# A change to a kernel

A Trainium2 kernel in raw Bass. Each change is traced through the code before it is run; then its result is given, and at the end why.

## The inputs

The reference program's inputs, by name, type and shape:

~~~text
x: float32 [16, 128, 144]
cond_1152: float32 [16, 144]
L0_cond_W_qkv: float32 [144, 432]
L0_cond_b_qkv: float32 [432]
L0_cond_W_proj: float32 [144, 144]
L0_cond_b_proj: float32 [144]
L0_cond_W_fc1: float32 [144, 576]
L0_cond_b_fc1: float32 [576]
L0_cond_W_fc2: float32 [576, 144]
L0_cond_b_fc2: float32 [144]
L0_cond_W_ada: float32 [144, 864]
L0_cond_b_ada: float32 [864]
L1_cond_g1: float32 [1]
L1_cond_g2: float32 [1]
L1_cond_qkv_w: float32 [432, 144]
L1_cond_qkv_b: float32 [432]
L1_cond_qg: float32 [1]
L1_cond_kg: float32 [1]
L1_cond_proj_w: float32 [144, 144]
L1_cond_proj_b: float32 [144]
L1_cond_fc1_w: float32 [576, 144]
L1_cond_fc1_b: float32 [576]
L1_cond_fc2_w: float32 [144, 576]
L1_cond_fc2_b: float32 [144]
L1_cond_ada_w: float32 [864, 144]
L1_cond_ada_b: float32 [864]
L2_cond_ln1_w: float32 [144]
L2_cond_ln1_b: float32 [144]
L2_cond_wq: float32 [144, 144]
L2_cond_wk: float32 [144, 144]
L2_cond_wv: float32 [144, 144]
L2_cond_wo: float32 [144, 144]
L2_cond_wo_b: float32 [144]
L2_cond_ln2_w: float32 [144]
L2_cond_ln2_b: float32 [144]
L2_cond_fc1_w: float32 [144, 576]
L2_cond_fc1_b: float32 [576]
L2_cond_fc2_w: float32 [576, 144]
L2_cond_fc2_b: float32 [144]
L2_cond_ada_w: float32 [144, 864]
L2_cond_ada_b: float32 [864]
L3_cond_w_qkv: float32 [144, 432]
L3_cond_b_qkv: float32 [432]
L3_cond_w_proj: float32 [144, 144]
L3_cond_b_proj: float32 [144]
L3_cond_qn_g: float32 [9]
L3_cond_qn_b: float32 [9]
L3_cond_kn_g: float32 [9]
L3_cond_kn_b: float32 [9]
L3_cond_w1: float32 [144, 576]
L3_cond_b1: float32 [576]
L3_cond_w2: float32 [576, 144]
L3_cond_b2: float32 [144]
L3_cond_w_ada: float32 [144, 864]
L3_cond_b_ada: float32 [864]
~~~

## The kernel

This version passes the check below. Parts that the changes do not touch are left out, as marked.

~~~python
from contextlib import ExitStack
import concourse.bass as bass
from concourse import mybir
F32 = mybir.dt.float32
BF16 = mybir.dt.bfloat16
I32 = mybir.dt.int32
ALU = mybir.AluOpType
ACT = mybir.ActivationFunctionType
AX_X = mybir.AxisListType.X
L = 4
B, T, C = 16, 128, 144
H = 16
D = C // H
P = 128
CR = C - P
KB = CR + 1
KS = 6 * CR + 3
FF = 4 * C
FC = (FF + P - 1) // P
FL = FF - (FC - 1) * P
PAIRS = B // 2
QKV, FC1, PROJ, ADA = 0, 3 * C, 3 * C + FF, 4 * C + FF
SCOLS = PROJ
WCOLS = ADA
ACOLS = 6 * C
SHIFT, SCALE, GATE = 0, C, 2 * C
SW = D + 1
NSLOT = 6
MROW = NSLOT * SW
HW = 64
GRP = 4
NG = H // GRP
VW = 32
HEAD_ORDER = [8 * (g // 2) + 2 * a + g % 2 for g in range(NG) for a in range(GRP)]
LN_EPS = (1e-6, None, 1e-5, 1e-6)
QK_EPS = 1e-5
TINY = 1e-24
MAGIC = float(0x5F3759DF)
KEY_FILL, QUERY_FILL, VALUE_FILL, FC2_FILL = (2, 0), (2, 0), 2, 2
START_FILL = 12
NORMED = (False, True, False, True)
Q_STEPS = {1: 14, 3: 16}
def build(nc, x_in, cT, wcat, wlast, masks, w2cat, aff, qkaff, ident, out):
    scratch = nc.dram_tensor("mod_scratch", (B, L, ACOLS), F32, kind="Internal").ap()
    ctx = ExitStack()
    with ctx:
        def sb(name, shape, dt=F32):
            return ctx.enter_context(nc.sbuf_tensor(name, shape, dt))
        def sem(name):
            return ctx.enter_context(nc.semaphore(name))
# ... lines 51 to 87 left out
        oT = sb("oT", [P, NG, T])
# ... lines 89 to 105 left out
        h2B = sb("h2B", [KS, 2, 2 * T], BF16)
        gT = sb("gT", [P, 2, FC, 2 * T])
        gated2 = sb("gated2", [P, 2, C])
        ada_a = sb("ada_a", [P, ACOLS])
# ... lines 110 to 118 left out
        bank = [ctx.enter_context(nc.psum_tensor(f"bank{i}", [P, 512], F32)) for i in range(8)]
# ... lines 120 to 122 left out
        set_ones, set_idb, silu_done, ada_mm, ada_sc, ada_b1, ada_mod, ada_gate, mod_out, set_qk = (
            sem(n) for n in ("set_ones", "set_idb", "silu_done", "ada_mm", "ada_sc", "ada_b1", "ada_mod",
                             "ada_gate", "mod_out", "set_qk"))
        hT_pe, qkv_pe, tk_pe, tq_pe, s_pe, mT_pe, st_pe, av_pe, ob_pe, oT_pe, proj_pe = (
            sem(n) for n in ("hT_pe", "qkv_pe", "tk_pe", "tq_pe", "s_pe", "mT_pe", "st_pe", "av_pe",
                             "ob_pe", "oT_pe", "proj_pe"))
        hs_mul, hs_rdy, hT_sb, x1_rdy, x2_rdy, rem_rdy, x3_rdy, slots_rdy, v_sb, kT_sb, qT_sb = (
            sem(n) for n in ("hs_mul", "hs_rdy", "hT_sb", "x1_rdy", "x2_rdy", "rem_rdy", "x3_rdy",
                             "slots_rdy", "v_sb", "kT_sb", "qT_sb"))
        mx_rdy, m_step, m_rdy, mT_sb, m_rows, e_rdy, ot_sb, rsum_rdy, o_rdy, oT_sb, gate_rdy, x_att = (
            sem(n) for n in ("mx_rdy", "m_step", "m_rdy", "mT_sb", "m_rows", "e_rdy", "ot_sb", "rsum_rdy",
                             "o_rdy", "oT_sb", "gate_rdy", "x_att"))
        qkv_sb, q_mid, q_gain, q_rdy = (sem(n) for n in ("qkv_sb", "q_mid", "q_gain", "q_rdy"))
        ld_ws, ws_step, ws_rdy, bs_step, bs_rdy, bs2_step, bs2_rdy = (
            sem(n) for n in ("ld_ws", "ws_step", "ws_rdy", "bs_step", "bs_rdy", "bs2_step", "bs2_rdy"))
        q_step = {l: sem(f"q_step{l}") for l in range(L) if NORMED[l]}
        h2T_pe, fc1_pe, fc2_pe, h2T_sb, gelu_rdy, gate2_rdy, x_mlp, hs2_mul, hs2_rdy = (
            sem(n) for n in ("h2T_pe", "fc1_pe", "fc2_pe", "h2T_sb", "gelu_rdy", "gate2_rdy", "x_mlp",
                             "hs2_mul", "hs2_rdy"))
        ln_mv, ln_sq, ln_sum = ([sem(f"{n}{k + 1}") for k in range(2)]
                                       for n in ("ln_mv", "ln_sq", "ln_sum"))
        ln1_var, ln1_rstd, xn1_rdy, ln2_var, ln2_rstd, xn2_rdy, out_done = (
            sem(n) for n in ("ln1_var", "ln1_rstd", "xn1_rdy", "ln2_var", "ln2_rstd", "xn2_rdy", "out_done"))
        def ge(eng, s, value):
            if isinstance(value, int) and value <= 0:
                return
            assert isinstance(value, int) or value.min_val > 0
            eng.wait_ge(s, value)
        def upto(l, b, per=1):
            return (b + (16 * l + 1)) * per
        def upto_p(l, j, per=1):
            return (j + (PAIRS * l + 1)) * per
        def upto_n(l, b, per=1):
            return (b + (16 * (l // 2) + 1)) * per
        def lags(l, behind=0):
            d = int(NORMED[l])
            return dict(ahead=-behind, qkv=behind, split=d + behind, score=1 + d + behind, prob=2 + d + behind,
                        out=3 + d + behind)
        def attention(eng, l, slot, behind=0):
            lag = lags(l, behind)
            first = lag["out"] + 1 + (lag["out"] + 1) % 2
            start = min(0, lag["ahead"])
            if l == 0:
                first += 2
            def plain(s):
                slot(l, s, lambda k: s - lag[k] if 0 <= s - lag[k] < B else None)
            for s in range(start, first):
                plain(s)
            end = B - 2 * behind
            with eng.Fori(first // 2, end // 2) as i:
                for u in range(2):
                    slot(l, first + u, lambda k, u=u: 2 * i + (u - lag[k]))
            for s in range(end, B + lag["out"]):
                plain(s)
        def mlp(eng, l, slot):
            def plain(j):
                slot(l, j, lambda k: j - k if 0 <= j - k < PAIRS else None)
            for j in (-2, -1, 0, 1):
                plain(j)
            with eng.Fori(1, PAIRS // 2 - 1) as i:
                for u in range(2):
                    slot(l, 2 + u, lambda k, u=u: 2 * i + (u - k))
            for j in (PAIRS - 2, PAIRS - 1, PAIRS):
                plain(j)
        def head(g, a):
            return HEAD_ORDER[GRP * g + a]
        def last(l, s, lag):
            return 0 <= s - 1 - lag < B
        def load_mod(eng, l, half):
            eng.dma_start((mod1, mod2)[half][:],
                          scratch[:, l, half * 3 * C:(half + 1) * 3 * C].partition_broadcast(P)
                          ).then_inc((ld_mod1, ld_mod2)[half], 16)
        def load_w(eng, l):
            eng.dma_start(wa[:, l % 2, :], wcat[l, 0:P, 0:WCOLS]).then_inc(ld_w[l % 2], 16)
            eng.dma_start(wb[:, l % 2, :], wcat[l, P:P + KB, PROJ:PROJ + C]).then_inc(ld_w[l % 2], 16)
            eng.dma_start(w2[:, l % 2], w2cat[l]).then_inc(ld_w[l % 2], 16)
        def load_ws(eng, l):
            ge(eng, ws_rdy, l)
            eng.dma_start(ws_raw[:], wlast[l]).then_inc(ld_ws, 16)
        block = ctx.enter_context(nc.Block())
        @block.sync
        def _(sp):
            sp.dma_start(c_a[:], cT[0:P, :]).then_inc(ld_const, 16)
            sp.dma_start(c_b[:], cT[P:C, :]).then_inc(ld_const, 16)
            sp.dma_start(idf[:], ident).then_inc(ld_const, 16)
            sp.dma_start(aff_sb[:], aff.partition_broadcast(B)).then_inc(ld_aff, 16)
            sp.dma_start(part_mask[:], masks).then_inc(ld_aff, 16)
            for l in range(L):
                if l:
                    sp.wait_ge(ada_mm, l)
                sp.dma_start(ada_a[:], wcat[l, 0:P, ADA:]).then_inc(ld_ada, 16)
                sp.dma_start(ada_b[:], wcat[l, P:P + KB, ADA:]).then_inc(ld_ada, 16)
                if l == 0:
                    for q in range(4):
                        sp.dma_start(x[:, 4 * q:4 * q + 4, :],
                                     x_in[4 * q:4 * q + 4].rearrange("b t c -> t b c")).then_inc(ld_x, 16)
                    sp.dma_start(qk_g[:], qkaff[:, 0, :].partition_broadcast(P)).then_inc(ld_aff, 16)
                    sp.dma_start(qk_b[:], qkaff[1, 1, :].partition_broadcast(P)).then_inc(ld_aff, 16)
                    load_ws(sp, 0)
                    load_w(sp, 0)
            sp.wait_ge(ada_mod, 2 * L)
            sp.wait_ge(ada_gate, L)
            sp.dma_start(scratch, m_sb[:]).then_inc(mod_out, 16)
            sp.wait_ge(mod_out, 16)
            load_mod(sp, 0, 0)
            load_mod(sp, 0, 1)
            load_w(sp, 1)
            load_ws(sp, 1)
            def slot(l, s, at):
                n = at("prob")
                if n is None:
                    return
                par = (s - lags(l)["prob"]) % 2
                sp.wait_ge(mT_sb, upto(l, n))
                for half in range(2):
                    sp.dma_start(qT[HW * half + MROW:HW * half + MROW + 3, par],
                                 mT[24 * half:24 * half + 24, par, :]).then_inc(m_rows, 16)
            for l in range(L):
                attention(sp, l, slot)
            for q in range(PAIRS):
                sp.wait_ge(x_mlp, upto_p(L - 1, q))
                sp.dma_start(out[2 * q:2 * q + 2].rearrange("b t c -> t b c"), x[:, 2 * q:2 * q + 2, :]
                             ).then_inc(out_done, 16)
            sp.wait_ge(out_done, 16 * PAIRS)
        @block.tensor
        def _(pe):
# ... lines 249 to 266 left out
            def keep_clock(b, count):
                for _ in range(count):
                    pe.matmul(bank[b][:], idb[:], busy[:], start=True, stop=True)
            def slot(l, s, at):
# ... lines 271 to 275 left out
                def qkv_read(n):
                    pe.wait_ge(qkv_sb, upto(l, n))
                    if not NORMED[l]:
                        pe.wait_ge(rem_rdy, upto(l, n))
                def key_scores(n, par, half):
                    ge(pe, e_rdy, upto(l, n, 4) - 4 + 2 * half)
                    keep_clock(6, KEY_FILL[half])
                    if half == 0:
                        pe.wait_ge(m_rows, upto(l, n, 32))
                    for a in range(GRP):
                        for odd in range(2):
                            r = slice(HW * odd, HW * odd + MROW + 3)
                            mm = pe.matmul(bank[6 + odd][:, a * T:(a + 1) * T], kT[r, par, GRP * half + a, :],
                                           qT[r, par, GRP * half + a, :], start=True, stop=True)
                            if a == GRP - 1:
                                mm.then_inc(st_pe, 1)
# ... lines 292 to 304 left out
                def values(n, par, g):
                    if g == 0:
# ... lines 307 to 309 left out
                        else:
                            pe.wait_ge(ot_sb, upto(l, n - 1))
                        keep_clock(3, VALUE_FILL)
                    pe.wait_ge(e_rdy, upto(l, n, 4) - 3 + g)
                    for a in range(GRP):
                        h = head(g, a)
                        mm = pe.matmul(bank[3][VW * a:VW * (a + 1), g * T:(g + 1) * T], v[:, par, h, :],
                                       e[:, g * GRP + a, :], start=True, stop=True, tile_position=(0, VW * a))
                    mm.then_inc(av_pe, 1)
                if s == 1:
                    keep_clock(7, START_FILL)
# ... lines 321 to 330 left out
                if nq is not None:
                    pe.wait_ge(bs_rdy, upto(l, nq))
                    if last(l, s, lag["out"]):
                        pe.wait_ge(oT_sb, upto(l, no - 1))
                    elif last(l, s, 0):
                        pe.wait_ge(hT_sb, upto(l, nq - 1))
                    par = s % 2
                    pe.transpose(bank[0][:, 0:P], hs[:, par, 0:P], idf[:])
                    pe.transpose(bank0b[0:KS, 2 * P:3 * P], bs[:, par, :], idb[:]).then_inc(hT_pe, 1)
                if no is not None:
                    values(no, (s - lag["out"]) % 2, 2)
                    values(no, (s - lag["out"]) % 2, 3)
                if np_ is not None:
                    if last(l, s, lag["out"]):
                        pe.wait_ge(gate_rdy, upto(l, no - 1))
                    elif last(l, s, lag["prob"]):
                        pe.wait_ge(mT_sb, upto(l, np_ - 1))
                    pe.wait_ge(m_rdy, upto(l, np_))
                    pe.transpose(bank2b[:, 0:P], m3[:, pp, :], idb[:]).then_inc(mT_pe, 1)
                if ns is not None:
                    if last(l, s, lag["prob"]):
                        pe.wait_ge(ot_sb, upto(l, ns + (lag["score"] - lag["prob"] - 1)))
                    elif last(l, s, lag["score"]):
                        pe.wait_ge(kT_sb, upto(l, ns - 1))
                    for i in range(H // 2):
                        tr = pe.transpose(bank3b[:, i * P:(i + 1) * P],
                                          stack[:, ps, H + 2 * i:H + 2 * i + 2, :], idb[:])
                    tr.then_inc(tk_pe, 1)
                if no is not None:
                    pe.wait_ge(ot_sb, upto(l, no))
                    if np_ is not None:
                        pe.wait_ge(mT_sb, upto(l, np_))
                    else:
                        pe.wait_ge(gate_rdy, upto(l, no - 1))
                    for g in range(NG):
                        tr = pe.transpose(bank[2][:, g * P:(g + 1) * P], oT[:, g, :], idf[:])
                    tr.then_inc(ob_pe, 1)
                if nq is not None:
                    if s == 0:
                        pe.wait_ge(ld_w[w], 48 * (l // 2 + 1))
                        pe.wait_ge(ws_rdy, l + 1)
                        if l:
                            pe.wait_ge(gate2_rdy, upto_p(l - 1, PAIRS - 1))
                    pe.wait_ge(hT_sb, upto(l, nq))
                    if ns is not None:
                        pe.wait_ge(qT_sb, upto(l, ns))
                    elif last(l, s, 0):
                        qkv_read(nq - 1)
                    pe.matmul(bank[1][:, 0:3 * C], hA[:], wa[:, w, QKV:QKV + 3 * C], start=True, stop=False)
                    pe.matmul(bank[1][:, 0:3 * C], hB[:], ws[:, w, QKV:QKV + 3 * C], start=False, stop=True
                              ).then_inc(qkv_pe, 1)
                if ns is not None:
                    query_scores(ns, ps, 0)
                if no is not None:
                    pe.wait_ge(o_rdy, upto(l, no))
                    if nq is not None:
                        pe.wait_ge(hT_sb, upto(l, nq))
                    else:
                        pe.wait_ge(oT_sb, upto(l, no - 1))
                    pe.transpose(bank[0][:, 0:P], o[:, 0:P], idf[:])
                    pe.transpose(bank[0][0:KB, P:2 * P], o[:, P:C + 1], idf[:]).then_inc(oT_pe, 1)
                if np_ is not None:
                    key_scores(np_, pp, 0)
                if ns is not None:
                    query_scores(ns, ps, 1)
                if no is not None:
                    pe.wait_ge(oT_sb, upto(l, no))
                    pe.matmul(bank[2][:, 0:C], otA[:], wa[:, w, PROJ:PROJ + C], start=True, stop=False)
                    pe.matmul(bank[2][:, 0:C], otB[:], wb[:, w, :], start=False, stop=True
                              ).then_inc(proj_pe, 1)
                if np_ is not None:
                    values(np_, pp, 0)
                    values(np_, pp, 1)
                    key_scores(np_, pp, 1)
            def mlp_slot(l, j, at):
                w = l % 2
                n = at(0)
                if n is not None:
                    par = j % 2
                    pe.wait_ge(bs2_rdy, upto_p(l, n))
                    if j == 0:
                        pe.wait_ge(oT_sb, upto(l, B - 1))
                    else:
                        pe.wait_ge(h2T_sb, upto_p(l, n - 1, 2))
                    for u in range(2):
                        pe.transpose(bank[0][:, u * P:(u + 1) * P], hs2[:, par, u, 0:P], idf[:])
                    for u in range(2):
                        tr = pe.transpose(bank0b[0:KS, (4 + u) * P:(5 + u) * P], bs2[:, par, u, :], idb[:])
                    tr.then_inc(h2T_pe, 1)
                n = at(1)
                if n is not None:
                    par = (j - 1) % 2
                    if j > 1:
                        pe.wait_ge(gate2_rdy, upto_p(l, n - 1))
                    keep_clock(1, FC2_FILL)
                    pe.wait_ge(gelu_rdy, upto_p(l, n, 3))
                    for u in range(2):
                        for c in range(FC):
                            k = P if c < FC - 1 else FL + 1
                            mm = pe.matmul(bank[1][:, u * C:(u + 1) * C], gT[0:k, par, c, u * T:(u + 1) * T],
                                           w2[0:k, w, c, :], start=(c == 0), stop=(c == FC - 1))
                    mm.then_inc(fc2_pe, 1)
                n = at(0)
                if n is not None:
                    par = j % 2
                    pe.wait_ge(h2T_sb, upto_p(l, n, 2))
                    if j == 0:
                        pe.wait_ge(gate_rdy, upto(l, B - 1))
                        pe.wait_ge(mx_rdy, upto(l, B - 1, 4))
                    for c in range(FC):
                        m = P if c < FC - 1 else FL
                        dst = bank[2 + 3 * par + c // 2][0:m, (c % 2) * 2 * T:(c % 2 + 1) * 2 * T]
                        cols = slice(FC1 + c * P, FC1 + c * P + m)
                        pe.matmul(dst, wa[:, w, cols], h2A[:, par, :], start=True, stop=False)
                        cols = slice(FC1 + c * P, FC1 + c * P + m)
                        mm = pe.matmul(dst, ws[:, w, cols], h2B[:, par, :], start=False, stop=True)
                        if c % 2 or c == FC - 1:
                            mm.then_inc(fc1_pe, 1)
            for l in range(L):
                attention(pe, l, slot)
                mlp(pe, l, mlp_slot)
        @block.scalar
        def _(act):
            act.wait_ge(ld_const, 48)
            act.wait_ge(set_ones, 1)
            act.activation(s_a[:], c_a[:], ACT.Silu).then_inc(silu_done, 1)
            act.activation(s_b[0:CR, :], c_b[:], ACT.Silu).then_inc(silu_done, 1)
            gates = m_sb[:].rearrange("b l (h k c) -> b l h k c", h=2, k=3)
            for l in range(L):
                act.wait_ge(ada_mm, l + 1)
                for half in range(2):
                    i = act.activation(gates[:, l, half, 2, :], bank[half][0:B, GATE:GATE + C],
                                       ACT.Tanh if l == 1 else ACT.Copy)
                i.then_inc(ada_gate, 1)
            def slot(l, s, at):
                lag = lags(l)
                n = at("qkv")
                if n is not None:
                    act.wait_ge(hT_pe, upto(l, n))
                    ge(act, qkv_pe, upto(l, n - 1))
                    act.copy(hA[:], bank[0][:, 0:P])
                    act.copy(hB[:], bank[0][0:KS, P:P + P // 2].bitcast(BF16)).then_inc(hT_sb, 1)
                n = at("prob")
                if n is not None:
                    par = (s - lag["prob"]) % 2
                    act.wait_ge(mT_pe, upto(l, n))
                    ge(act, m_rows, upto(l, n - 2, 32))
                    act.copy(mT[:, par, :], bank[2][0:48, 0:P // 2].bitcast(BF16)).then_inc(mT_sb, 1)
                n = at("score")
                if n is not None:
                    par = (s - lag["score"]) % 2
                    act.wait_ge(tk_pe, upto(l, n))
                    ge(act, st_pe, upto(l, n - 2, 4))
                    act.copy(kT[:, par], bank[3][:].bitcast(BF16)).then_inc(kT_sb, 1)
                    act.wait_ge(qkv_sb, upto(l, n))
                    ge(act, av_pe, upto(l, n - 2, 4))
                    act.copy(v[:, par, :, 0:D],
                             qkv[:, par, 2 * C:3 * C].rearrange("p (h d) -> p h d", d=D)).then_inc(v_sb, 1)
                def first_part():
# ... lines 490 to 493 left out
                    if NORMED[l]:
                        act.wait_ge(q_rdy, upto_n(l, n))
                        src = qy[:, par, :]
                    else:
                        act.wait_ge(qkv_pe, upto(l, n))
                        src = bank[1][:, 0:2 * C]
                    ge(act, tq_pe, upto(l, n - 2))
                    ge(act, tk_pe, upto(l, n - 2))
                    act.copy(stack[:, par, :, 0:D], src.rearrange("p (h d) -> p h d", d=D)).then_inc(x1_rdy, 1)
                def copy_qkv():
                    n = at("qkv")
                    if n is not None:
                        act.wait_ge(qkv_pe, upto(l, n))
                        if s >= 2:
                            act.wait_ge(v_sb, upto(l, n - 2))
                            if NORMED[l]:
                                act.wait_ge(q_mid, upto_n(l, n - 2))
                        cols = slice(0 if NORMED[l] else 2 * C, 3 * C)
                        act.copy(qkv[:, s % 2, cols], bank[1][:, cols]).then_inc(qkv_sb, 1)
                if NORMED[l]:
                    first_part()
                    copy_qkv()
                else:
                    copy_qkv()
                    first_part()
                def exps(groups):
                    n = at("prob")
                    if n is None:
                        return
                    for g in groups:
                        act.wait_ge(st_pe, upto(l, n, 4) - 3 + g)
                        ge(act, av_pe, upto(l, n - 1, 4) - 3 + g)
                        act.activation(e[:, g * GRP:(g + 1) * GRP, :], bank[6 + g % 2][:], ACT.Exp,
                                       scale=float(D) ** -0.5).then_inc(e_rdy, 1)
                n = at("out")
                if n is not None:
                    act.wait_ge(oT_pe, upto(l, n))
                    ge(act, proj_pe, upto(l, n - 1))
                    act.copy(otA[:], bank[0][:, 0:P])
                    act.copy(otB[:], bank[0][0:KB, P:2 * P]).then_inc(oT_sb, 1)
                exps((0,))
                n = at("split")
                if n is not None:
                    par = (s - lag["split"]) % 2
                    act.wait_ge(rem_rdy, upto(l, n))
                    act.copy(stack[:, par, :, 3 * SW:3 * SW + D],
                             rem[:, par, :].rearrange("p (h d) -> p h d", d=D)).then_inc(x2_rdy, 1)
                exps((1,))
                exps((2, 3))
                n = at("prob")
                if n is not None:
                    act.wait_ge(av_pe, upto(l, n, 4))
                    ge(act, ob_pe, upto(l, n - 1))
                    act.copy(oT[:], bank[3][:]).then_inc(ot_sb, 1)
            def mlp_slot(l, j, at):
                n = at(0)
                if n is None:
                    return
                par = j % 2
                act.wait_ge(h2T_pe, upto_p(l, n))
                ge(act, fc1_pe, upto_p(l, n - 2, 3))
                act.copy(h2A[:, par, :], bank[0][:, 0:2 * P]).then_inc(h2T_sb, 1)
                act.copy(h2B[:, par, :], bank[0][0:KS, 2 * P:3 * P].bitcast(BF16)).then_inc(h2T_sb, 1)
                ge(act, fc2_pe, upto_p(l, n - 2))
                for k in range(3):
                    act.wait_ge(fc1_pe, upto_p(l, n, 3) - 2 + k)
                    m = P if k < 2 else FL
                    cs = slice(2 * k, min(2 * k + 2, FC))
                    width = 4 * T if k < 2 else 2 * T
                    act.activation(gT[0:m, par, cs, :], bank[2 + 3 * par + k][0:m, 0:width],
                                   ACT.Gelu_apprx_tanh if l < 2 else ACT.Gelu).then_inc(gelu_rdy, 1)
            for l in range(L):
                attention(act, l, slot)
                if l + 1 < L:
                    act.wait_ge(gate_rdy, upto(l, B - 1))
                    load_mod(act, l + 1, 0)
                    if l:
                        load_ws(act, l + 1)
                mlp(act, l, mlp_slot)
                if l + 1 < L:
                    act.wait_ge(gate2_rdy, upto_p(l, PAIRS - 1))
                    load_mod(act, l + 1, 1)
                    if l + 2 < L:
                        load_w(act, l + 2)
        @block.vector
        def _(dve):
            dve.memset(s_b[:], 1.0).then_inc(set_ones, 1)
            dve.memset(zeros[:], 0.0)
            dve.memset(m3[:], 0.0)
            dve.memset(busy[:], 1.0)
            dve.memset(half_neg[:], -0.5).then_inc(set_ones, 1)
            dve.memset(stack[:], 0.0).then_inc(set_ones, 1)
            dve.memset(v[:], 0.0).then_inc(set_ones, 1)
            dve.memset(bs[:, :, 6 * CR:KS], 1.0)
            dve.memset(bs2[:, :, :, 6 * CR:KS], 1.0)
            dve.memset(o[:, C:C + 1], 1.0)
            dve.memset(gT[FL:FL + 1, :, FC - 1, :], 1.0).then_inc(set_ones, 1)
            dve.wait_ge(set_ones, 4)
            dve.memset(stack[:, :, H:2 * H, MROW:MROW + 3], -1.0)
# ... lines 593 to 601 left out
            for l in range(L):
# ... lines 603 to 615 left out
                i.then_inc(ada_mod, 1)
            def split_weights(l):
                dve.wait_ge(ld_ws, 16 * (l + 1))
                if l >= 2:
                    dve.wait_ge(fc1_pe, upto_p(l - 2, PAIRS - 1, 3))
                dve.tensor_copy(ws_part[:], ws_raw[:]).then_inc(ws_step, 1)
                dve.wait_ge(ws_step, 3 * l + 1)
                dve.scalar_tensor_tensor(out=ws_tmp[:], in0=ws_part[:], scalar=part_mask[:, 0:1], in1=ws_raw[:],
                                         op0=ALU.mult, op1=ALU.add).then_inc(ws_step, 1)
                dve.wait_ge(ws_step, 3 * l + 2)
                dve.tensor_copy(ws_part[:], ws_tmp[:]).then_inc(ws_step, 1)
                dve.wait_ge(ws_step, 3 * l + 3)
                dve.scalar_tensor_tensor(out=ws[:, l % 2, :], in0=ws_part[:], scalar=part_mask[:, 1:2],
                                         in1=ws_tmp[:], op0=ALU.mult, op1=ALU.add).then_inc(ws_rdy, 1)
            def statistics(l, j, k):
# ... lines 631 to 636 left out
                i.then_inc(ln_mv[k], 1)
                dve.wait_ge(ln_mv[k], upto_p(l, j))
                if LN_EPS[l] is None:
                    dve.tensor_tensor(var[:, k, :], mv[:, k, :, 0], mv[:, k, :, 0], ALU.mult
# ... lines 641 to 645 left out
                    dve.tensor_scalar(var[:, k, :], var[:, k, :], float(C), TINY, ALU.mult, ALU.max
                                      ).then_inc(var_s, 1)
                else:
                    dve.tensor_scalar(var[:, k, :], mv[:, k, :, 1], LN_EPS[l], None, ALU.add).then_inc(var_s, 1)
            def normalise(l, j, k):
                rstd_s, done = ((ln1_rstd, xn1_rdy), (ln2_rstd, xn2_rdy))[k]
                dve.wait_ge(rstd_s, upto_p(l, j))
                for u in range(2):
                    dst, src = xn[:, bass.ds(2 * j + u, 1), :], x[:, bass.ds(2 * j + u, 1), :]
                    if LN_EPS[l] is None:
                        i = dve.tensor_scalar(dst, src, rstd[:, k, u:u + 1], None, ALU.mult)
                    else:
                        i = dve.tensor_scalar(dst, src, mv[:, k, u, 0:1], rstd[:, k, u:u + 1],
                                              ALU.subtract, ALU.mult)
                i.then_inc(done, 1)
            split_weights(0)
            dve.wait_ge(ld_x, 64)
            for j in range(2):
                statistics(0, j, 0)
                normalise(0, j, 0)
            with dve.Fori(2, PAIRS) as j:
                statistics(0, j, 0)
                normalise(0, j, 0)
            def rsqrt_heads(link):
                link(dve.tensor_scalar(qt1[:].bitcast(I32), qss[:].bitcast(I32), 1, None,
                                       ALU.arith_shift_right))
                link(dve.tensor_scalar(qrs[:].bitcast(I32), qt1[:].bitcast(I32), -1.0, MAGIC,
                                       ALU.mult, ALU.add))
                for _ in range(3):
                    link(dve.scalar_tensor_tensor(out=qt1[:], in0=qrs[:], scalar=-0.5, in1=qss[:],
                                                  op0=ALU.mult, op1=ALU.mult))
                    link(dve.tensor_tensor(qt2[:], qt1[:], qrs[:], ALU.mult))
                    link(dve.scalar_tensor_tensor(out=qrs[:], in0=qt2[:], scalar=1.5, in1=qrs[:],
                                                  op0=ALU.add, op1=ALU.mult))
            def heads(ap):
                return ap.rearrange("p (h d) -> p h d", d=D)
            def each_head(ap):
                return ap.unsqueeze(2).to_broadcast([P, 2 * H, D])
            def slot(l, s, at):
                lag = lags(l)
                def query_stack():
                    n = at("score")
                    if n is None:
                        return
                    par = (s - lag["score"]) % 2
                    dve.wait_ge(tq_pe, upto(l, n))
                    ge(dve, st_pe, upto(l, n - 2, 4))
                    dve.tensor_copy(qT[:, par], bank[1][:].bitcast(BF16)).then_inc(qT_sb, 1)
                def remainder():
                    n = at("split")
                    if n is None:
                        return
                    par = (s - lag["split"]) % 2
                    src = qy[:, par, :] if NORMED[l] else bank[1][:, 0:2 * C]
                    dve.wait_ge(x1_rdy, upto(l, n))
                    ge(dve, x3_rdy, upto(l, n - 2, 2))
                    dve.tensor_tensor(heads(rem[:, par, :]), heads(src), stack[:, par, :, 0:D], ALU.subtract
                                      ).then_inc(rem_rdy, 1)
                query_stack()
                n = at("out")
                if n is not None:
                    acc = bank[2][:].rearrange("p (h w) -> p h w", w=VW)
                    dve.wait_ge(ob_pe, upto(l, n))
                    ge(dve, oT_pe, upto(l, n - 1))
                    dve.reciprocal(rsum[:], acc[:, :, D]).then_inc(rsum_rdy, 1)
                    dve.wait_ge(rsum_rdy, upto(l, n))
# ... lines 712 to 714 left out
                def maxima(groups):
                    n = at("score")
                    if n is None:
                        return
                    par = (s - lag["score"]) % 2
                    for g in groups:
                        dve.wait_ge(s_pe, upto(l, n, 4) - 3 + g)
                        if g == 0:
                            ge(dve, m_rdy, upto(l, n - 2))
                        dve.tensor_reduce(mx[:, par, g * GRP:(g + 1) * GRP],
                                          bank[4 + g % 2][:].rearrange("p (h k) -> p h k", k=T), AX_X, ALU.max
                                          ).then_inc(mx_rdy, 1)
                maxima((0, 1))
                n = at("split")
# ... lines 729 to 746 left out
                if NORMED[l] and n is not None:
                    qk = qkv[:, s % 2, 0:2 * C]
                    y = qy[:, s % 2, :]
                    dve.wait_ge(qkv_sb, upto(l, n))
                    ge(dve, x1_rdy, upto(l, n - 2))
                    ge(dve, rem_rdy, upto(l, n - 2))
                    steps = Q_STEPS[l]
                    done = [0]
                    def link(i):
                        done[0] += 1
                        i.then_inc(q_step[l], 1)
                        dve.wait_ge(q_step[l], steps * n + done[0])
# ... lines 759 to 764 left out
                    if l == 3:
                        link(dve.tensor_scalar(qss[:], qss[:], 1.0 / D, QK_EPS, ALU.mult, ALU.add))
                    else:
                        link(dve.tensor_scalar(qss[:], qss[:], TINY, None, ALU.max))
                    rsqrt_heads(link)
# ... lines 770 to 772 left out
            def mlp_slot(l, j, at):
                n2, n3 = at(-1), at(-2)
                if n2 is not None:
                    if j == -1:
                        dve.wait_ge(hs_rdy, upto(l, B - 1))
                    normalise(l, n2, 1)
                if n3 is not None:
                    dve.wait_ge(ld_x, 64)
                    dve.wait_ge(x_att, upto(l, 2 * n3 + 1))
                    statistics(l, n3, 1)
                n = at(1)
                if n is not None:
                    if j == 1:
                        dve.wait_ge(ld_mod2, 16 * (l + 1))
                    dve.wait_ge(fc2_pe, upto_p(l, n))
                    ge(dve, x_mlp, upto_p(l, n - 1))
                    dve.tensor_tensor(gated2[:], bank[1][:, 0:2 * C].rearrange("p (u c) -> p u c", u=2),
                                      mod2[:, bass.ds(2 * n, 2), GATE:GATE + C], ALU.mult).then_inc(gate2_rdy, 1)
                    dve.wait_ge(gate2_rdy, upto_p(l, n))
                    xx = x[:, bass.ds(2 * n, 2), :]
                    dve.tensor_tensor(xx, xx, gated2[:], ALU.add).then_inc(x_mlp, 1)
                    if l + 1 < L:
                        dve.wait_ge(ld_x, 64)
                        dve.wait_ge(x_mlp, upto_p(l, n))
                        statistics(l + 1, n, 0)
                if n is not None and l + 1 < L:
                    dve.wait_ge(hs2_rdy, upto_p(l, n))
                    normalise(l + 1, n, 0)
                if j == 1 and l + 1 < L:
                    split_weights(l + 1)
            for l in range(L):
                attention(dve, l, slot)
                mlp(dve, l, mlp_slot)
        @block.gpsimd
        def _(pool):
            def rstd_of(l, j, k):
                var_s, rstd_s, done = ((ln1_var, ln1_rstd, xn1_rdy), (ln2_var, ln2_rstd, xn2_rdy))[k]
                pool.wait_ge(var_s, upto_p(l, j))
                ge(pool, done, upto_p(l, j - 1))
                pool.tensor_tensor(rstd[:, k, :], var[:, k, :], half_neg[:], ALU.pow).then_inc(rstd_s, 1)
            def heads(ap):
                return ap.rearrange("p (h d) -> p h d", d=D)
            def split_last(dst, rest, src, m, step, steps, done):
                slots = dst[:, :, 0:6 * CR].rearrange("p m (k c) -> p m k c", c=CR)
                zero = zeros[:].unsqueeze(1).unsqueeze(1)
                for u in range(m):
                    i = pool.tensor_tensor(slots[:, u, 0:3], src[:, u:u + 1, :].to_broadcast([P, 3, CR]),
# ... lines 820 to 831 left out
            for j in range(2):
                rstd_of(0, j, 0)
            with pool.Fori(2, PAIRS) as j:
                rstd_of(0, j, 0)
            def slot(l, s, at):
                lag = lags(l, 1)
                n = at("split")
                if n is not None:
                    par = (s - lag["split"]) % 2
                    slots = stack[:, par, :, 0:MROW].rearrange("p h (k d) -> p h k d", d=SW)
                    pool.wait_ge(x2_rdy, upto(l, n))
                    for who, k in ((slice(0, H), 5), (slice(H, 2 * H), 4)):
                        pool.tensor_tensor(slots[:, who, k, 0:D], heads(rem[:, par, :])[:, who, :],
                                           slots[:, who, 3, 0:D], ALU.subtract).then_inc(x3_rdy, 1)
                n = at("score")
                if n is not None:
                    par = (s - lag["score"]) % 2
                    parts = m3[:, par, 0:3 * H].rearrange("p (e j h a) -> p e j h a", e=2, j=3, h=2)
                    full = mx[:, par, :].rearrange("p (h e a) -> p e h a", h=2, e=2)
                    rest = mrem[:, par, :].rearrange("p (h e a) -> p e h a", h=2, e=2)
                    pool.wait_ge(mx_rdy, upto(l, n, 4))
                    ge(pool, mT_pe, upto(l, n - 2))
                    zero = zeros[:].rearrange("p (h e a) -> p e h a", h=2, e=2)
                    pool.tensor_tensor(parts[:, :, 0], full, zero, ALU.add).then_inc(m_step, 1)
                    pool.wait_ge(m_step, upto(l, n, 3) - 2)
                    pool.tensor_tensor(rest, full, parts[:, :, 0], ALU.subtract).then_inc(m_step, 1)
                    pool.wait_ge(m_step, upto(l, n, 3) - 1)
                    pool.tensor_tensor(parts[:, :, 1], rest, zero, ALU.add).then_inc(m_step, 1)
                    pool.wait_ge(m_step, upto(l, n, 3))
                    pool.tensor_tensor(parts[:, :, 2], rest, parts[:, :, 1], ALU.subtract
                                       ).then_inc(m_rdy, 1)
                n = at("qkv")
                if NORMED[l] and n is not None:
                    y = qy[:, (s - 1) % 2, :]
                    pool.wait_ge(q_mid, upto_n(l, n))
                    if l == 1:
                        pool.tensor_tensor(y, y, qk_g[:, 0, :], ALU.mult).then_inc(q_rdy, 1)
                    else:
                        pool.tensor_tensor(y, y, qk_g[:, 1, :], ALU.mult).then_inc(q_gain, 1)
                        pool.wait_ge(q_gain, n + 1)
                        pool.tensor_tensor(y, y, qk_b[:], ALU.add).then_inc(q_rdy, 1)
                n = at("out")
                if n is not None:
                    xx = x[:, bass.ds(n, 1), :]
                    pool.wait_ge(gate_rdy, upto(l, n))
                    pool.tensor_tensor(xx, xx, gated[:].unsqueeze(1), ALU.add).then_inc(x_att, 1)
                n = at("ahead")
                if n is not None:
                    par = (s + 1) % 2
                    if s == -1:
                        pool.wait_ge(ld_mod1, 16 * (l + 1))
                        pool.wait_ge(xn1_rdy, upto_p(l, PAIRS - 1))
                    ge(pool, hT_pe, upto(l, n - 2))
                    h = hs[:, par:par + 1, 0:C]
                    pool.tensor_tensor(h, xn[:, bass.ds(n, 1), :], mod1[:, bass.ds(n, 1), SCALE:SCALE + C],
                                       ALU.mult).then_inc(hs_mul, 1)
                    pool.wait_ge(hs_mul, upto(l, n))
                    pool.tensor_tensor(h, h, mod1[:, bass.ds(n, 1), SHIFT:SHIFT + C], ALU.add
                                       ).then_inc(hs_rdy, 1)
                    pool.wait_ge(hs_rdy, upto(l, n))
                    split_last(bs[:, par:par + 1, :], bs_rem[:, par:par + 1, :], hs[:, par:par + 1, P:C], 1,
                               bs_step, upto(l, n, 3), bs_rdy)
            def mlp_slot(l, j, at):
                n2, n3, n = at(-1), at(-2), at(1)
                if n2 is not None:
                    par = (j + 1) % 2
                    pool.wait_ge(xn2_rdy, upto_p(l, n2))
                    if j == -1:
                        pool.wait_ge(ld_mod2, 16 * (l + 1))
                    ge(pool, h2T_pe, upto_p(l, n2 - 2))
                    h = hs2[:, par, :, 0:C]
                    b = bass.ds(2 * n2, 2)
                    pool.tensor_tensor(h, xn[:, b, :], mod2[:, b, SCALE:SCALE + C], ALU.mult
                                       ).then_inc(hs2_mul, 1)
                    pool.wait_ge(hs2_mul, upto_p(l, n2))
                    pool.tensor_tensor(h, h, mod2[:, b, SHIFT:SHIFT + C], ALU.add).then_inc(hs2_rdy, 1)
                    pool.wait_ge(hs2_rdy, upto_p(l, n2))
                    split_last(bs2[:, par], bs2_rem[:, par], hs2[:, par, :, P:C], 2, bs2_step,
                               upto_p(l, n2, 3), bs2_rdy)
                if n3 is not None:
                    rstd_of(l, n3, 1)
                if n is not None and l + 1 < L:
                    rstd_of(l + 1, n, 0)
            for l in range(L):
                attention(pool, l, slot, behind=1)
                mlp(pool, l, mlp_slot)
def pack(i):
    import numpy as np
    def f(name):
        return np.asarray(i[name])
    one = np.ones((C,), np.float32)
    zero = np.zeros((C,), np.float32)
    wcat = np.zeros((L, C + 1, WCOLS + ACOLS), np.float32)
    w2cat = np.zeros((L, P, FC, C), np.float32)
    names = [
        ("L0_cond_W_qkv", "L0_cond_b_qkv", "L0_cond_W_proj", "L0_cond_b_proj", "L0_cond_W_fc1", "L0_cond_b_fc1",
         "L0_cond_W_ada", "L0_cond_b_ada", "L0_cond_W_fc2", "L0_cond_b_fc2"),
        ("L1_cond_qkv_w", "L1_cond_qkv_b", "L1_cond_proj_w", "L1_cond_proj_b", "L1_cond_fc1_w", "L1_cond_fc1_b",
         "L1_cond_ada_w", "L1_cond_ada_b", "L1_cond_fc2_w", "L1_cond_fc2_b"),
        (None, None, "L2_cond_wo", "L2_cond_wo_b", "L2_cond_fc1_w", "L2_cond_fc1_b",
# ... lines 932 to 935 left out
    for l, row in enumerate(names):
        for k, (at, width) in enumerate(((QKV, 3 * C), (PROJ, C), (FC1, FF), (ADA, ACOLS))):
            if row[2 * k] is None:
                for m, name in enumerate(("L2_cond_wq", "L2_cond_wk", "L2_cond_wv")):
                    wcat[l, 0:C, at + m * C:at + (m + 1) * C] = f(name)
                continue
            w = f(row[2 * k])
            w = w.T if l == 1 else w
            wcat[l, 0:C, at:at + width] = w.reshape(H, D, C)[HEAD_ORDER].reshape(C, C) if at == PROJ else w
            wcat[l, C, at:at + width] = f(row[2 * k + 1])
        w = f(row[8])
        w = w.T if l == 1 else w
        for c in range(FC):
            m = P if c < FC - 1 else FL
            w2cat[l, 0:m, c, :] = w[c * P:c * P + m]
        w2cat[l, FL, FC - 1, :] = f(row[9])
    wlast = np.concatenate([np.tile(wcat[:, P:C, 0:SCOLS], (1, 6, 1)), np.tile(wcat[:, C:C + 1, 0:SCOLS], (1, 3, 1))],
# ... lines 953 to 965 left out
    qkaff[1, 0] = np.concatenate([np.tile(f("L3_cond_qn_g"), H), np.tile(f("L3_cond_kn_g"), H)])
    qkaff[1, 1] = np.concatenate([np.tile(f("L3_cond_qn_b"), H), np.tile(f("L3_cond_kn_b"), H)])
# ... lines 968 to 978 left out
def kernel(**inputs):
# ... lines 980 to 984 left out
    for name, a in pack(inputs).items():
        arrays[f"in_{name}"] = a
        args.append(nc.dram_tensor(f"in_{name}", a.shape, mybir.dt.from_np(a.dtype), kind="ExternalInput").ap())
    args.append(nc.dram_tensor("out_x", (B, T, C), mybir.dt.from_np(np.dtype("float32")),
# ... lines 989 to 992 left out
~~~

## The check

Each version is built for the chip and then run in the instruction-level simulator with its race detector on. The run must end, and the outputs must be finite and agree with the reference within bounds. A version can fail by a data race, a semaphore race, a deadlock, NaN or inf, wrong values, a read of memory that it has not written, or a refusal by the build. The simulator fills memory that was never written with NaN and refuses most reads of bytes that still belong to an earlier tile. The race detector takes semaphore waits and drains, with what follows from them, as order. Queue order serves between TensorE's matmuls and transposes, except in the row-tile case below; on another engine it does not order a compute instruction's write after an earlier compute instruction's read, whatever the distance. It also counts as data races, when nothing orders them, two engines on one PSUM bank and 32-partition quadrant, reads included; two matmuls from different row tiles of one tiling mode into one bank and quadrant; and two Pool instructions in which different Q7 cores both read or both write the same 16 partitions, the cores being counted from each operand's start partition. A wait on an engine's compute instruction covers its earlier compute instructions. Most reads of SBUF or PSUM bytes last written under another tensor's name are refused, padding included.

## Change 1, to the kernel above

~~~diff
--- before.py
+++ after.py
@@ -158,7 +158,7 @@
             d = int(NORMED[l])
             return dict(ahead=-behind, qkv=behind, split=d + behind, score=1 + d + behind, prob=2 + d + behind,
                         out=3 + d + behind)
-        def attention(eng, l, slot, behind=0):
+        def attention(eng, l, slot, behind=0, before_last=lambda: None):
             lag = lags(l, behind)
             first = lag["out"] + 1 + (lag["out"] + 1) % 2
             start = min(0, lag["ahead"])
@@ -172,13 +172,19 @@
             with eng.Fori(first // 2, end // 2) as i:
                 for u in range(2):
                     slot(l, first + u, lambda k, u=u: 2 * i + (u - lag[k]))
-            for s in range(end, B + lag["out"]):
+            for s in range(end, B - 1 + lag["out"]):
                 plain(s)
+            before_last()
+            plain(B - 1 + lag["out"])
+        def mlp_plain(l, j, slot):
+            slot(l, j, lambda k: j - k if 0 <= j - k < PAIRS else None)
+        def mlp_first(l, slot):
+            for j in (-2, -1, 0):
+                mlp_plain(l, j, slot)
         def mlp(eng, l, slot):
             def plain(j):
-                slot(l, j, lambda k: j - k if 0 <= j - k < PAIRS else None)
-            for j in (-2, -1, 0, 1):
-                plain(j)
+                mlp_plain(l, j, slot)
+            plain(1)
             with eng.Fori(1, PAIRS // 2 - 1) as i:
                 for u in range(2):
                     slot(l, 2 + u, lambda k, u=u: 2 * i + (u - k))
@@ -385,8 +391,10 @@
                     pe.wait_ge(o_rdy, upto(l, no))
                     if nq is not None:
                         pe.wait_ge(hT_sb, upto(l, nq))
+                    elif no < B - 1:
+                        pe.wait_ge(oT_sb, upto(l, no - 1))
                     else:
-                        pe.wait_ge(oT_sb, upto(l, no - 1))
+                        pe.wait_ge(h2T_sb, upto_p(l, 0, 2))
                     pe.transpose(bank[0][:, 0:P], o[:, 0:P], idf[:])
                     pe.transpose(bank[0][0:KB, P:2 * P], o[:, P:C + 1], idf[:]).then_inc(oT_pe, 1)
                 if np_ is not None:
@@ -409,7 +417,7 @@
                     par = j % 2
                     pe.wait_ge(bs2_rdy, upto_p(l, n))
                     if j == 0:
-                        pe.wait_ge(oT_sb, upto(l, B - 1))
+                        pe.wait_ge(oT_sb, upto(l, B - 2))
                     else:
                         pe.wait_ge(h2T_sb, upto_p(l, n - 1, 2))
                     for u in range(2):
@@ -435,11 +443,14 @@
                     par = j % 2
                     pe.wait_ge(h2T_sb, upto_p(l, n, 2))
                     if j == 0:
+                        pe.wait_ge(mx_rdy, upto(l, B - 1, 4))
+                        pe.wait_ge(e_rdy, upto(l, B - 1, 4))
+                    elif j == 1:
                         pe.wait_ge(gate_rdy, upto(l, B - 1))
-                        pe.wait_ge(mx_rdy, upto(l, B - 1, 4))
+                        pe.wait_ge(ot_sb, upto(l, B - 1))
                     for c in range(FC):
                         m = P if c < FC - 1 else FL
-                        dst = bank[2 + 3 * par + c // 2][0:m, (c % 2) * 2 * T:(c % 2 + 1) * 2 * T]
+                        dst = bank[5 - 3 * par + c // 2][0:m, (c % 2) * 2 * T:(c % 2 + 1) * 2 * T]
                         cols = slice(FC1 + c * P, FC1 + c * P + m)
                         pe.matmul(dst, wa[:, w, cols], h2A[:, par, :], start=True, stop=False)
                         cols = slice(FC1 + c * P, FC1 + c * P + m)
@@ -447,7 +458,7 @@
                         if c % 2 or c == FC - 1:
                             mm.then_inc(fc1_pe, 1)
             for l in range(L):
-                attention(pe, l, slot)
+                attention(pe, l, slot, before_last=lambda: mlp_first(l, mlp_slot))
                 mlp(pe, l, mlp_slot)
         @block.scalar
         def _(act):
@@ -560,15 +571,15 @@
                     m = P if k < 2 else FL
                     cs = slice(2 * k, min(2 * k + 2, FC))
                     width = 4 * T if k < 2 else 2 * T
-                    act.activation(gT[0:m, par, cs, :], bank[2 + 3 * par + k][0:m, 0:width],
+                    act.activation(gT[0:m, par, cs, :], bank[5 - 3 * par + k][0:m, 0:width],
                                    ACT.Gelu_apprx_tanh if l < 2 else ACT.Gelu).then_inc(gelu_rdy, 1)
             for l in range(L):
-                attention(act, l, slot)
+                attention(act, l, slot, before_last=lambda: mlp_first(l, mlp_slot))
                 if l + 1 < L:
                     act.wait_ge(gate_rdy, upto(l, B - 1))
                     load_mod(act, l + 1, 0)
-                    if l:
-                        load_ws(act, l + 1)
+                    if l + 2 < L:
+                        load_ws(act, l + 2)
                 mlp(act, l, mlp_slot)
                 if l + 1 < L:
                     act.wait_ge(gate2_rdy, upto_p(l, PAIRS - 1))
@@ -683,6 +694,8 @@
                 return ap.unsqueeze(2).to_broadcast([P, 2 * H, D])
             def slot(l, s, at):
                 lag = lags(l)
+                if s == B and l + 1 < L:
+                    split_weights(l + 1)
                 def query_stack():
                     n = at("score")
                     if n is None:
@@ -798,10 +811,8 @@
                 if n is not None and l + 1 < L:
                     dve.wait_ge(hs2_rdy, upto_p(l, n))
                     normalise(l + 1, n, 0)
-                if j == 1 and l + 1 < L:
-                    split_weights(l + 1)
             for l in range(L):
-                attention(dve, l, slot)
+                attention(dve, l, slot, before_last=lambda: mlp_first(l, mlp_slot))
                 mlp(dve, l, mlp_slot)
         @block.gpsimd
         def _(pool):
@@ -913,7 +924,7 @@
                 if n is not None and l + 1 < L:
                     rstd_of(l + 1, n, 0)
             for l in range(L):
-                attention(pool, l, slot, behind=1)
+                attention(pool, l, slot, behind=1, before_last=lambda: mlp_first(l, mlp_slot))
                 mlp(pool, l, mlp_slot)
 def pack(i):
     import numpy as np
~~~

### Trace

1. Hunks in order.
- `attention` gains `before_last`, called between slot B-2+out and slot B-1+out. `mlp_first` runs MLP slots -2, -1, 0 there, and `mlp` starts at j=1.
- PE, `o` transposes into `bank[0]`: for no=15 the wait becomes `h2T_sb` at `upto_p(l, 0, 2)`.
- PE MLP j=0: the bank 0 wait drops from `oT_sb` of item 15 to item 14.
- PE FC1: waits are split. j=0 takes `mx_rdy` and `e_rdy`, j=1 takes `gate_rdy` and `ot_sb`. Banks become `5 - 3 * par`: 5, 6, 7 for par 0 and 2, 3, 4 for par 1.
- PE, ACT, DVE and Pool all pass `before_last`. ACT Gelu reads the renumbered banks.
- ACT issues `load_ws(l + 2)` under `l + 2 < L`.
- DVE moves `split_weights(l + 1)` from MLP j=1 to attention slot s=16.

2. Slot numbers for l=0. `lags(0)` gives score 1, prob 2, out 3. Slots 16, 17, 18 are plain, and `before_last` falls between 17 and 18. Slot 17 has prob=15 and out=14; slot 18 has only out=15. Pool with behind=1 has out=4; its slot 18 has out=14, then comes `mlp_first`, then slot 19 with out=15. For l=1, out is 4 and prob is 3: slot 18 has prob=15 and slot 19 has out=15. A middle slot, s=10 at l=0, has prob=8 and out=7.

3. `split_weights(1)` at DVE slot 16. It waits `ld_ws` at 32. SP issued `load_ws(sp, 1)`, whose `ws_rdy >= 1` comes from `split_weights(0)`. It writes `ws[:, 1]`, not read in layer 0. For l=1 it builds `ws[:, 0]` behind `fc1_pe` at `upto_p(0, 7, 3)` = 24, after all layer 0 FC1. Layer 2's load comes from ACT at the end of layer 0 attention, behind `ws_rdy >= 2`, which slot 16 posts. Layer 3's is issued at the end of layer 1 attention behind `ws_rdy >= 3`. The counts 3l+1 to 3l+3 keep their order. The `s == B` test holds once per layer, because slots inside the loop have s=`first + u`, below 16. No fault here.

4. Do DVE and Pool get through their first MLP slots?
- DVE j=-2 waits `x_att` at 1 and computes statistics 0.
- DVE j=-1 waits `hs_rdy` at 16, normalises pair 0, and waits `x_att` at 3.
- DVE j=0 waits `x_att` at 5.
- Pool posted `x_att` through item 14 before `mlp_first`, using `gate_rdy` through 15, which DVE posts in slot 17.
- Pool j=-2 does `rstd_of` 0. At j=-1 it waits `xn2_rdy` and `ld_mod2`, and makes `hs2` and `bs2` for pair 0.

None of these printed waits needs attention item 15's output, so `bs2_rdy` reaches 1. The omitted parts of `statistics` and `split_last` are not guessed at.

5. PE at `mlp_first`, j=0. It waits `bs2_rdy` at 1 and `oT_sb` at `upto(0, 14)` = 15. ACT copied `otA` and `otB` of item 14 in slot 17, so bank 0's last reader is covered. PE transposes and posts `h2T_pe` = 1. It then meets `pe.wait_ge(h2T_sb, upto_p(l, n, 2))`, value 2. The only increments of `h2T_sb` are ACT's two copies in `mlp_slot`, j=0. Can ACT reach them?

6. ACT slot 17, l=0, ends with prob n=15:
`act.wait_ge(av_pe, upto(l, n, 4))`, value (15+1)*4 = 64, then the copy of `bank[3]` into `oT` and `ot_sb`. This precedes ACT's `mlp_first`. Who posts increments 61 to 64 of `av_pe`? Each call of `values` ends with `mm.then_inc(av_pe, 1)`. PE slot 17, under `np_`, calls `values(np_, pp, 0)` and `values(np_, pp, 1)` for item 15, giving 61 and 62. The other two calls stand under `if no is not None:` as `values(no, ..., 2)` and `values(no, ..., 3)`. For item 15, no=15 only in slot 18.

7. Was that crossing harmless before? In slot s=10 ACT waits for `av_pe` of item 8 at 36. PE posts 33 and 34 at the end of slot 10, then 35 and 36 near the start of slot 11, before anything there that needs ACT past slot 10. ACT ran one wait into PE's next slot, and the next slot followed directly. Now `mlp_first` stands between PE slots 17 and 18.

8. Does some printed line break the circle? PE slot 17 itself completes. `key_scores(15, pp, 1)` waits `e_rdy` at 64-4+2 = 62, which `exps((0,))` and `exps((1,))` give. It then brings `st_pe` to 64. `exps((2, 3))` waits `av_pe` of item 14 at 59 and 60, posted at the start of PE slot 17, so `e_rdy` reaches 64. ACT then stands at `av_pe >= 64` with the value 62.

PE's MLP j=-2 and j=-1 issue nothing, since at(0) and at(1) are None. In j=0, PE stands at `h2T_sb >= 2` with the value 0. Slot 18, with its `values` calls, is behind that wait in PE's own stream. The ACT copy is behind `av_pe >= 64` in ACT's stream. Each waits for the other. Engines have their own instruction streams and meet only through semaphores (the Trainium skill, "Trainium Architecture — The Big Picture"), so no later instruction overtakes either wait.

9. Could the omitted PE lines 321 to 330 issue `values(15, ., 2)` earlier? The printed calls for groups 0 to 3 already give the four increments per item that `upto(l, n, 4)` counts. Extra calls would also upset the printed waits `upto(l, n - 1, 4) - 3 + g`. Those lines are unchanged as well. The finding holds on what is printed.

10. Remaining places.
- FC1 par 0 uses banks 5, 6, 7. `mx_rdy` at 64 frees 5 and `e_rdy` at 64 frees 6 and 7.
- FC1 par 1 uses banks 2, 3, 4, behind `gate_rdy` and `ot_sb` of item 15. Bank 4's maxima are covered by the earlier `mx_rdy` wait.
- The final `o` transpose into bank 0 waits both `h2T_sb` increments, so ACT's reads are complete.
- ACT and PE both use `5 - 3 * par + k`; k=2, par 0 gives bank 7, the last one.
- No new operand shape appears.

11. Weighing. Bank, load and weight moves close on their waits. The stop at the first `mlp_first` of layer 0 is certain on every schedule: PE holds at `h2T_sb >= 2`, and ACT holds at `av_pe >= 64` with 62 posted. No data race was found among the accesses before it. The forecast is a deadlock in layer 0, before the last attention slot.

Verdict before the run: it deadlocks (chance of passing: 3 in 100).

### Result

The version deadlocked.

~~~text
DeadlockException: Deadlock detected!
simulate(): machine quiescent with 6 timeline(s) still parked — deadlock:
  Core 0: PE waits for ACT, ACT waits for PE.
  The program has branches, so an instruction said to be still to come may never run.
  Core 0: PE is stuck at I-1222 (EventSemaphore, just before kernel.py:455): h2T_sb (Sem168) is 0 and must be >= 2. ACT I-5126 (TensorCopy, kernel.py:566) would add 1, but comes 2 instructions after I-5123, where ACT is stuck; 47 more instructions would add to it.
  Core 0: ACT is stuck at I-5123 (EventSemaphore, just before kernel.py:558): av_pe (Sem125) is 62 and must be >= 64. PE I-1237 (Matmult, kernel.py:322) would add 1, but comes 14 instructions after I-1222, where PE is stuck; 89 more instructions would add to it.
  Core 0: DVE is stuck at I-7049 (EventSemaphore, just before kernel.py:723): ob_pe (Sem126) is 15 and must be >= 16. PE I-1248 (Matmult, kernel.py:372) would add 1, but comes 23 instructions after I-1222, where PE is stuck; 22 more instructions would add to it.
  Core 0: PL is stuck at I-10275 (TensorTensor, kernel.py:888): gate_rdy (Sem150) is 15 and must be >= 16. DVE I-7055 (TensorTensor, kernel.py:757) would add 1, but comes 4 instructions after I-7049, where DVE is stuck; 22 more instructions would add to it.
  Core 0: SP is stuck at I-125 (DMACopy, kernel.py:244): mT_sb (Sem143) is 16 and must be >= 17. ACT I-5275 (TensorCopy, kernel.py:489) would add 1, but comes 85 instructions after I-5123, where ACT is stuck; 21 more instructions would add to it.
~~~

## Trying a fix

Steps 6 and 8 found this fault: `h2T_sb` at 0 of 2 holds PE, `av_pe` at 62 of 64 holds ACT. A repair must post item 15's groups 2 and 3 before `mlp_first`. PE's slot 17 serves, because their `e_rdy` counts already come before ACT's wait.

~~~diff
--- before.py
+++ after.py
@@ -344,5 +344,5 @@
                     pe.transpose(bank[0][:, 0:P], hs[:, par, 0:P], idf[:])
                     pe.transpose(bank0b[0:KS, 2 * P:3 * P], bs[:, par, :], idb[:]).then_inc(hT_pe, 1)
-                if no is not None:
+                if no is not None and s < B - 1 + lag["out"]:
                     values(no, (s - lag["out"]) % 2, 2)
                     values(no, (s - lag["out"]) % 2, 3)
@@ -411,4 +411,7 @@
                     values(np_, pp, 1)
                     key_scores(np_, pp, 1)
+                    if s == B - 1 + lag["prob"]:
+                        values(np_, pp, 2)
+                        values(np_, pp, 3)
             def mlp_slot(l, j, at):
                 w = l % 2
~~~

After `key_scores(15, pp, 1)` ACT can bring `e_rdy` to 64 without PE's MLP, so `av_pe` reaches 64, ACT copies `oT`, and both enter `mlp_first`. The last slot skips the two calls, keeping four increments per item in the same order. Bank 3 is rewritten only behind `ot_sb`. Layers 1 and 3 follow through `lag`. The remaining risk is a fault in the early MLP slots that the deadlock hid, or in an unprinted line. Chance of passing: 84 in 100.

The patched version passed the check.

The run confirms that item 15's four `av_pe` increments can come before `mlp_first` and that the check finds nothing behind the deadlock; the patched version was not run on a chip. The patch cures the fault. It gives up an overlap: PE now waits for item 15's last two `e_rdy` counts before pair 0's MLP transposes. The sentence that a repair must post groups 2 and 3 before `mlp_first` was too strict: ACT's wait and `oT` copy could instead move behind `mlp_first`.

## Why change 1 failed

The rule is that a wait placed before an inserted block must not need an increment that another engine issues after a wait inside that block which is met only by work the first engine does after its own wait. Here it follows from the order of the printed code. ACT's wait for all four `values` groups also stood in the starting kernel, where PE's last slot followed directly and posted the last two without ACT's MLP work. By the Trainium skill, engines run separate instruction streams and meet through semaphores, so a chip would hang too (not run).

The trace in hindsight. The forecast was right, and steps 6 to 8 decided it. Step 5 has one slip: "The only increments of `h2T_sb` are ACT's two copies in `mlp_slot`, j=0". Those two copies run for every pair, and the message counts 47 further instructions; the j=0 ones are merely the first, so the finding stands. Step 4 gives DVE's `x_att` waits as 1, 3 and 5; `upto(l, 2 * n3 + 1)` adds one, so the values are 2, 4 and 6, which Pool's 15 increments still cover. Step 9 touches left-out lines but reasons from the printed counts, and the message bears it out. Step 4's doubt about omitted parts is settled for pair 0: DVE is parked at `ob_pe` 15 and Pool at `gate_rdy` 15, both beyond `mlp_first`. The other moves, which step 10 found closed, passed the check in the patched version.

To carry over. When a block of work is inserted between two software-pipelined slots on several engines, list each wait that stands before it and check that its last increments are not issued behind a wait in the block that the waiting engine must first meet from inside the block.
